# A change to a kernel

A Trainium2 kernel in raw Bass. Each change is traced through the code before it is run; then its result is given, and at the end why.

## The inputs

From the reference program:

~~~python
kernel_name = 'mk_prb_d1_jaxref_r8_4614e4'
~~~

The reference program's inputs, by name, type and shape:

~~~text
L0_attn_inputs: float32 [4, 512, 128]
L0_attn_Wq: float32 [1024, 128]
L0_attn_Wk: float32 [256, 128]
L0_attn_Wv: float32 [256, 128]
L0_attn_Wo: float32 [128, 1024]
L0_attn_q_norm_w: float32 [64]
L0_attn_k_norm_w: float32 [64]
L0_ffn_qweights: int32 [6, 128, 128]
L0_ffn_scales: float32 [6, 128, 8]
L0_ffn_biases: float32 [6, 128]
L0_ffn_lora_a: float32 [6, 32, 128]
L0_ffn_lora_b: float32 [6, 128, 32]
L0_ffn_ln_gamma: float32 [3, 128]
L0_ffn_ln_beta: float32 [3, 128]
~~~

## The kernel

This version passes the check below. Parts that the changes do not touch are left out, as marked.

~~~python
from contextlib import ExitStack
import numpy as np
import concourse.bass as bass
from concourse import mybir
from concourse.alu_op_type import AluOpType as ALU
F32 = mybir.dt.float32
F32R = mybir.dt.float32r
I32 = mybir.dt.int32
ACT = mybir.ActivationFunctionType
AX = mybir.AxisListType
B, L, D = 4, 512, 128
P = 128
NT = L // P
H, KV, DH = 16, 4, 64
HG = H // KV
NV = HG + 1
NQK = NV * DH
NPROJ = NQK + DH
RAW = NPROJ + 1
FB, R, QG = 3, 32, 16
LN_EPS, RMS_EPS = 1e-5, 1e-6
SLOTS = 16
GROUPS = 4
SCRATCH = {0: ("maxrow", 1), 1: ("ffn1", 0), 2: ("turn", 0), 3: ("turn", 1), 4: ("proj", 0), 5: ("proj", 1),
           6: ("proj", 2), 7: ("proj", 3), 8: ("ffn_turn", 0), 9: ("maxrow", 0), 10: ("turn", 2),
           11: ("out_turn", 0), 12: ("out_turn", 1), 13: ("out", 0), 14: ("ffn2", 0), 15: ("final", 0)}
def batch_uses(first, last):
    uses, count = {}, 0
    for g in range(GROUPS):
        for s in range(SLOTS):
            kind, arg = SCRATCH[s]
            if first and g == 0 and 11 <= s <= 13:
                kind, arg = "xn_turn", s - 10
            absent = {
                "ffn1": g == FB, "ffn_turn": g == FB, "ffn2": g == FB,
                "turn": last and g >= 2, "proj": last and g >= 1,
                "out_turn": first and g == 0, "out": first and g == 0, "final": first or g > 0,
                "maxrow": last and g == 3 and arg == 0, "xn_turn": False,
            }[kind]
            if not absent:
                uses[g, s] = (kind, arg, count)
                count += 1
    assert first or last or count % 2 == 0
    return uses, count
class Use:
    def __init__(self, number, batches_before, per_batch):
        self.bank = number % 2
        self.before = number // 2 + batches_before * (per_batch // 2)
def wait(eng, sem, value):
    if not isinstance(value, int) or value > 0:
        eng.wait_ge(sem, value)
def attention_ffn(nc, x, wq, wk, wv, wo, q_w, k_w, qweights, scales, biases, biases_t, lora_a, lora_b_t,
                  gamma_t, beta_t, cos, sin, identity, out):
    with ExitStack() as ctx:
        def sb(name, shape, dt=F32):
            return ctx.enter_context(nc.sbuf_tensor(name, shape, dt))
        def sem(name):
            return ctx.enter_context(nc.semaphore(name))
# ... lines 59 to 67 left out
        raw = [sb(f"raw{i}", [P, NT, RAW]) for i in range(GROUPS)]
        crossed = sb("crossed", [P, NT, NQK])
        rotated = [sb(f"rotated{i}", [P, NT, NQK]) for i in range(2)]
        ss = sb("ss", [P, NT * NV])
        sum_eps = sb("sum_eps", [P, NT * NV])
        rms_rs = sb("rms_rs", [P, NT * NV])
        minus_half = sb("minus_half", [P, NT * NV])
        rms_eps = sb("rms_eps", [P, NT * NV])
        early_ss = [sb(f"early_ss{i}", [P, NT * NV]) for i in range(2)]
        early_sum_eps = [sb(f"early_sum_eps{i}", [P, NT * NV]) for i in range(2)]
        early_rs = [sb(f"early_rs{i}", [P, NT * NV]) for i in range(2)]
        ln_eps = sb("ln_eps", [P, B * NT])
        q_split = [sb(f"q_split{i}", [P, HG, L], F32R) for i in range(GROUPS)]
        q_hi = [sb(f"q_hi{i}", [P, HG, L], F32R) for i in range(GROUPS)]
# ... lines 82 to 102 left out
        f_mv = sb("f_mv", [P, NT, 2])
        f_var = sb("f_var", [P, NT])
        f_rs = sb("f_rs", [P, NT])
        y_t = sb("y_t", [P, L])
        out_tok = sb("out_tok", [P, NT, D])
        def bank(name):
            return ctx.enter_context(nc.psum_tensor(name, [P, 512], F32))
# ... lines 110 to 118 left out
        out_stored = sem("out_stored")
# ... lines 120 to 130 left out
        dve_step = sem("dve_step")
# ... lines 132 to 137 left out
        squared = sem("squared")
        ss_ready = sem("ss_ready")
        x_again = sem("x_again")
        early_squared = sem("early_squared")
        early_ss_ready = sem("early_ss_ready")
        early_rms = sem("early_rms")
# ... lines 144 to 157 left out
        f_agg = sem("f_agg")
        f_varred = sem("f_varred")
        f_rsdone = sem("f_rsdone")
        f_norm = sem("f_norm")
        x_tok = [f.rearrange("p (t d) -> p t d", d=D) for f in (y_t[:], h[1], h[2], h[3])]
        early_crossed = raw[3][:, :, 0:NQK]
        w_qkv = xn_t[:, L:4 * L].rearrange("p (g n) -> p g n", g=KV)
        probs0 = probs[0][:].rearrange("p a b -> p (a b)")
        early_squares = probs0[:, 0:NT * NQK].rearrange("p (t n) -> p t n", n=NQK)
# ... lines 167 to 176 left out
        scale_rep = o_t[:].rearrange("p a b -> p (a b)")[:, 0:2 * FB * D]
        PRO = [("xn_turn", 0)] + [("proj", 0, t) for t in range(NT)]
        PRO += [("proj", m, t) for m in (1, 2) for t in range(NT)] + [("turn", 0, j) for j in range(3)]
        PRO += [("maxrow", 0)] + [("turn", 1, j) for j in range(3)]
        pro = {use: Use(n, 0, 0) for n, use in enumerate(PRO)}
        kinds = {"first": batch_uses(True, False), "mid": batch_uses(False, False), "last": batch_uses(False, True)}
        per_first, per_mid, per_last = (kinds[k][1] for k in ("first", "mid", "last"))
        def use_at(kind, b, g, s):
            use = kinds[kind][0].get((g, s))
            if not use:
                return None
            number = len(PRO) + use[2] + (0 if kind == "first" else per_first)
            return use[0], use[1], Use(number, 0 if kind == "first" else b - 1, per_mid)
# ... lines 190 to 193 left out
        def full(eng, u):
            eng.wait_ge(scratch_full[u.bank], u.before + 1)
            return scratch_ps[u.bank]
        def read(eng, u):
            eng.wait_ge(scratch_free[u.bank], u.before + 1)
        def halves(ap):
            return ap.rearrange("p t (j s d) -> p t j s d", s=2, d=half)
        def batches(eng, body):
            body("first", 0)
            with eng.Fori(1, B - 1) as b:
                body("mid", b)
            body("last", B - 1)
        FFN_LOADS = 3 + D // QG + FB + 3
        half = DH // 2
        ALL = slice(None)
        block = ctx.enter_context(nc.Block())
        @block.sync
        def _(sp):
            def load(dst, src, s):
                sp.dma_start(dst, src).then_inc(s, 16)
# ... lines 214 to 239 left out
            def place_max(u, slot, part):
                read(sp, u)
                sp.dma_start(q_hi[slot][64:65, 2 * part:2 * part + 2, :].bitcast(F32),
                             max_row[part][:].bitcast(F32)).then_inc(max_placed, 16)
            def copy_hi(m, slot, pair):
                sp.wait_ge(hi_ready, m * 6 + 4 + 2 * pair)
                sp.dma_start(q_split[slot][0:64, 2 * pair:2 * pair + 2, :].bitcast(F32),
                             q_hi[slot][0:64, 2 * pair:2 * pair + 2, :].bitcast(F32)).then_inc(hi_copied[pair], 16)
            def body(kind, b):
                for g in range(GROUPS):
                    n = b * GROUPS + g
                    place_max(use_at(kind, b, g, 0)[2], g, 1)
                    if use_at(kind, b, g, 3):
                        copy_hi(n + 2, (g + 2) % GROUPS, 0)
                    if not (kind == "last" and g == 3):
                        place_max(use_at(kind, b, g, 9)[2], (g + 1) % GROUPS, 0)
                    if use_at(kind, b, g, 10):
                        copy_hi(n + 2, (g + 2) % GROUPS, 1)
                    if g == 1 and kind != "first":
                        read(sp, use_at(kind, b, 0, 15)[2])
                        dst = out[B - 2:B - 1] if kind == "last" else out[bass.ds(b - 1, 1)]
                        sp.dma_start(dst.rearrange("o (t p) d -> p (o t) d", p=P), out_tok[:]).then_inc(out_stored, 16)
                    if g == 3 and kind != "first":
                        sp.wait_ge(out_stored, 16 * b)
                        src = x[B - 1:B] if kind == "last" else x[bass.ds(b, 1)]
                        sp.dma_start(out_tok[:], src.rearrange("o (t p) d -> p (o t) d", p=P)).then_inc(x_again, 16)
            sp.dma_start(out_tok[:], x[0].rearrange("(t p) d -> p t d", p=P)).then_inc(x_again, 16)
            copy_hi(0, 0, 0)
            copy_hi(0, 0, 1)
            place_max(pro["maxrow", 0], 0, 0)
            copy_hi(1, 1, 0)
            copy_hi(1, 1, 1)
            batches(sp, body)
            read(sp, epi[3])
            sp.dma_start(out[B - 1].rearrange("(t p) d -> p t d", p=P), out_tok[:]).then_inc(out_stored, 16)
            sp.wait_ge(out_stored, 16 * B)
        @block.gpsimd
        def _(pool):
# ... lines 278 to 283 left out
            def layernorm_power(call, count, tiles):
                pool.wait_ge(ln_agg, count)
                nc.gpsimd.tensor_tensor(ln_var[:, tiles], ln_mv[:, tiles, 1], ln_eps[:, tiles],
                                        ALU.add).then_inc(ln_varred, 1)
                pool.wait_ge(ln_varred, call)
                nc.gpsimd.tensor_tensor(ln_rs[:, tiles], ln_var[:, tiles], minus_half[:, 0:tiles.stop - tiles.start],
                                        ALU.pow).then_inc(ln_rsdone, 1)
            layernorm_power(1, 1, slice(0, NT))
            for m in range(2):
                pool.wait_ge(early_ss_ready, m + 1)
                nc.gpsimd.tensor_tensor(early_sum_eps[m][:], early_ss[m][:], rms_eps[:],
                                        ALU.add).then_inc(early_rms, 1)
                pool.wait_ge(early_rms, 2 * m + 1)
                nc.gpsimd.tensor_tensor(early_rs[m][:], early_sum_eps[m][:], minus_half[:],
                                        ALU.pow).then_inc(early_rms, 1)
            pool.wait_ge(tables_set, 2 * NT)
            def rotate(m, last_two, slot, parity, turned=()):
                r, dst = raw[slot], rotated[parity]
                steps = (m - 2) * 6
                for u in last_two:
                    read(pool, u)
                for u in turned:
                    full(pool, u)
                nc.gpsimd.tensor_tensor(dst[:], r[:, :, 0:NQK], r[:, :, 0:NQK], ALU.mult).then_inc(squared, 1)
                for s in range(2):
                    nc.gpsimd.tensor_tensor(halves(crossed[:])[:, :, :, s, :], halves(r[:, :, 0:NQK])[:, :, :, 1 - s, :],
                                            halves(sin_w[:])[:, :, :, s, :], ALU.mult).then_inc(pool_step, 1)
                pool.wait_ge(ss_ready, m - 1)
                nc.gpsimd.tensor_tensor(sum_eps[:], ss[:], rms_eps[:], ALU.add).then_inc(pool_step, 1)
                nc.gpsimd.tensor_tensor(dst[:], r[:, :, 0:NQK], cos_w[:], ALU.mult).then_inc(pool_step, 1)
                pool.wait_ge(pool_step, steps + 4)
                nc.gpsimd.tensor_tensor(rms_rs[:], sum_eps[:], minus_half[:], ALU.pow).then_inc(pool_step, 1)
                nc.gpsimd.tensor_tensor(dst[:], dst[:], crossed[:], ALU.add).then_inc(pool_step, 1)
                pool.wait_ge(pool_step, steps + 6)
                d3 = dst[:].rearrange("p t (j d) -> p (t j) d", d=DH)
                nc.gpsimd.tensor_tensor(d3, d3, rms_rs[:].unsqueeze(2).to_broadcast([P, NT * NV, DH]),
                                        ALU.mult).then_inc(rotated_ready, 1)
            rotate(2, (pro["proj", 2, NT - 2], pro["proj", 2, NT - 1]), 2, 0, [pro["turn", 0, j] for j in (1, 2)])
            def body(kind, b):
                for g in range(GROUPS):
                    n = b * GROUPS + g
                    if g < FB:
                        k = b * FB + g
                        pool.wait_ge(f_agg, k + 1)
                        nc.gpsimd.tensor_tensor(f_var[:], f_mv[:, :, 1], ln_eps[:, 0:NT], ALU.add).then_inc(f_varred, 1)
                        pool.wait_ge(f_varred, k + 1)
                        nc.gpsimd.tensor_tensor(f_rs[:], f_var[:], minus_half[:, 0:NT], ALU.pow).then_inc(f_rsdone, 1)
                    if kind == "first" and g == 0:
                        layernorm_power(2, 2, slice(NT, B * NT))
                    if use_at(kind, b, g, 7):
                        rotate(n + 3, (use_at(kind, b, g, 6)[2], use_at(kind, b, g, 7)[2]), (g + 3) % GROUPS, (g + 3) % 2)
            batches(pool, body)
        @block.scalar
        def _(act):
            def copy(u, dst, src):
                nc.scalar.activation(dst, full(act, u)[src], ACT.Copy).then_inc(scratch_free[u.bank], 1)
            def copy_raw(u, slot, t):
                copy(u, raw[slot][:, t, 0:NPROJ], (slice(None), slice(0, NPROJ)))
            def round_hi(u, slot, j):
                ps = full(act, u)
                for k in range(2):
                    if j == 0:
                        dst, src = k_hi[slot][64 * k:64 * k + 64, :], ps[64:128, :]
                    else:
                        dst, src = q_hi[slot][0:64, 2 * j - 2 + k, :], ps[64 * k:64 * k + 64, :]
                    nc.scalar.activation(dst, src, ACT.Copy).then_inc(hi_ready, 1)
            def copy_max(u, part, placed):
                wait(act, max_placed, placed)
                copy(u, max_row[part][:], (slice(0, 8), slice(0, P)))
            def exp(n, s):
                j = n * SLOTS + s
                if s % NT == 0:
                    wait(act, pv_full, n * HG + s // NT - 1)
                act.wait_ge(score_full, j + 1)
                nc.scalar.activation(probs[s // NT % 2][:, s % NT, :], score_ps[s % 2][:],
                                     ACT.Exp).then_inc(exp_done, 1)
            def square(m, last_two):
                wait(act, early_ss_ready, m)
                for u in last_two:
                    read(act, u)
                nc.scalar.activation(early_squares, raw[m][:, :, 0:NQK], ACT.Square).then_inc(early_squared, 1)
            def round_w(g):
                nc.scalar.activation(w_hi[:, g, :], w_qkv[:, g, :], ACT.Copy).then_inc(w_hi_ready, 1)
            act.wait_ge(w_in, 16 * 4)
            round_w(0)
            for use in PRO:
                u = pro[use]
                if use[0] == "xn_turn":
                    nc.scalar.activation(xn_hi[:], full(act, u)[:], ACT.Copy).then_inc(xn_hi_ready, 1)
                    copy(u, xn_t[:, 0:L], ALL)
                    for g in range(1, KV):
                        round_w(g)
                elif use[0] == "proj":
                    copy_raw(u, use[1], use[2])
                    if use[1] < 2 and use[2] == NT - 1:
                        square(use[1], [pro["proj", use[1], t] for t in (NT - 2, NT - 1)])
                elif use[0] == "turn":
                    round_hi(u, use[1], use[2])
                else:
                    copy_max(u, 0, 0)
            def body(kind, b):
                for g in range(GROUPS):
                    n = b * GROUPS + g
                    for s in range(SLOTS):
                        exp(n, s)
                        if g == 1 and s == 0 and kind != "last":
                            nc.scalar.activation(xn_hi[:], xn_t[:, bass.ds((b + 1) * L, L)] if kind == "mid" else
                                                 xn_t[:, L:2 * L], ACT.Copy).then_inc(xn_hi_ready, 1)
                        use = use_at(kind, b, g, s)
                        if not use:
                            continue
                        what, arg, u = use
                        if what == "proj":
                            copy_raw(u, (g + 3) % GROUPS, arg)
                        elif what == "turn":
                            round_hi(u, (g + 2) % GROUPS, arg)
                        elif what == "maxrow":
                            copy_max(u, arg, n * 32 + (0 if arg else 16))
                        elif what == "out_turn":
                            copy(u, o_t[:, arg, :], ALL)
                        elif what == "ffn_turn":
                            nc.scalar.activation(act_t, full(act, u)[:], ACT.Gelu, bias=bet[:, g:g + 1],
                                                 scale=gam[:, g:g + 1]).then_inc(scratch_free[u.bank], 1)
                        elif what == "xn_turn":
                            copy(u, xn_t[:, arg * L:(arg + 1) * L], ALL)
                        elif what == "out" and g == 1:
                            copy(u, y_t[:], ALL)
# ... lines 411 to 414 left out
        def _(pe):
            def begin(u):
                wait(pe, scratch_free[u.bank], u.before)
                return scratch_ps[u.bank]
            def turn4(u, tiles):
                ps = begin(u)
                for c in range(NT):
                    last = nc.tensor.transpose(ps[:, c * P:(c + 1) * P], tiles(c), ident[:])
                last.then_inc(scratch_full[u.bank], 1)
# ... lines 424 to 429 left out
            def turn_heads(u, m, parity, j):
                pe.wait_ge(rotated_ready, m + 1)
                lo = NQK - P if j == 0 else (j - 1) * P
                turn4(u, lambda t: rotated[parity][:, t, lo:lo + P])
            def max_tile(m, slot, s, turned=()):
                if s % 8 == 0:
                    pe.wait_ge(hi_copied[s // 8], m * 16 + 16)
                    for u in turned:
                        read(pe, u)
                wait(pe, max_done, m * SLOTS + s - 1)
                nc.tensor.matmul(max_ps[s % 2][:], q_split[slot][:, s // NT, (s % NT) * P:(s % NT + 1) * P],
                                 k_hi[slot][:], start=True, stop=True).then_inc(max_full, 1)
            def max_row_turn(u, m, slot, part):
                pe.wait_ge(max_done, m * SLOTS + 8 * part + 8)
                nc.tensor.transpose(begin(u)[0:8, 0:P], neg_max[slot][:, 8 * part:8 * part + 8],
                                    ident[:]).then_inc(scratch_full[u.bank], 1)
# ... lines 446 to 477 left out
            for use in PRO:
# ... lines 479 to 490 left out
                else:
# ... lines 492 to 494 left out
                            mm = nc.tensor.matmul(pv_ps[i // 4][:, i % 4 * D:(i % 4 + 1) * D], la[:, i, :],
                                                  lb[:, i, :], start=True, stop=True)
                        mm.then_inc(lora_ready, 1)
                    turn_heads(u, use[1], use[1] % 2, use[2])
                    if use[1] == 1:
                        max_tile(0, 0, 8 + use[2], turned)
            for s in range(8 + 3, SLOTS):
                max_tile(0, 0, s, turned)
            pe.wait_ge(w_o_in, 16)
            pe.wait_ge(w_lo_ready, KV)
            def body(kind, b):
                for g in range(GROUPS):
                    n = b * GROUPS + g
                    for s in range(SLOTS):
# ... lines 509 to 511 left out
                        if what == "proj":
                            pe.wait_ge(xn_cur_ready, b + (1 if g == 0 else 2))
                            project(u, (g + 3) % GROUPS, arg)
                        elif what == "turn":
                            turn_heads(u, n + 2, g % 2, arg)
                        elif what == "maxrow" and arg == 1:
                            max_row_turn(u, n, g, 1)
                        elif what == "maxrow":
                            max_row_turn(u, n + 1, (g + 1) % GROUPS, 0)
# ... lines 521 to 545 left out
                        elif what == "final":
                            read(pe, use_at(kind, b, 0, 13)[2])
                            turn4(u, lambda t: y_t[:, t * P:(t + 1) * P])
                        if not (kind == "last" and g == 3):
                            max_tile(n + 1, (g + 1) % GROUPS, s)
                        hd = s // NT - 1
                        if hd >= 0:
# ... lines 553 to 564 left out
        def _(dve):
            def x_stats(b):
                dve.wait_ge(x_in[b], 16)
                for t in range(b * NT, (b + 1) * NT):
                    last = nc.vector.bn_stats(ln_stats[:, t, :], x_tok[b][:, t - b * NT, :])
                last.then_inc(ln_stat, 1)
            def x_aggregate(b):
                dve.wait_ge(ln_stat, b + 1)
                for t in range(b * NT, (b + 1) * NT):
                    last = nc.vector.bn_aggr(ln_mv[:, t, :], ln_stats[:, t, :])
                return last
            def x_norm(b):
                dve.wait_ge(ln_rsdone, 1 if b == 0 else 2)
                for t in range(b * NT, (b + 1) * NT):
                    last = nc.vector.tensor_scalar(x_tok[b][:, t - b * NT, :], x_tok[b][:, t - b * NT, :], ln_mv[:, t, 0:1],
                                                   ln_rs[:, t:t + 1], ALU.subtract, ALU.mult)
                last.then_inc(xn_tok_ready, 1)
            def sum_squares(m, parity):
                dve.wait_ge(squared, m - 1)
                nc.vector.tensor_reduce(ss[:], rotated[parity][:].rearrange("p t (j d) -> p (t j) d", d=DH), AX.X,
                                        ALU.add).then_inc(ss_ready, 1)
            def sum_squares_early(m):
                dve.wait_ge(early_squared, m + 1)
                nc.vector.tensor_reduce(early_ss[m][:], early_squares.rearrange("p t (j d) -> p (t j) d", d=DH), AX.X,
                                        ALU.add).then_inc(early_ss_ready, 1)
            def split(u, m, slot, j):
                ps = full(dve, u)
                dve.wait_ge(hi_ready, m * 6 + 2 * j + 2)
                if j == 0:
                    last = nc.vector.tensor_tensor(k_lo[slot][0:64, :], ps[64:128, :],
                                                   k_hi[slot][0:64, :].bitcast(F32), ALU.subtract)
                else:
                    for k in range(2):
                        head = 2 * j - 2 + k
                        last = nc.vector.tensor_tensor(q_split[slot][64:128, head, :], ps[64 * k:64 * k + 64, :],
                                                       q_hi[slot][0:64, head, :].bitcast(F32), ALU.subtract)
                last.then_inc(scratch_free[u.bank], 1)
            def reduce_max(m, slot, s):
                dve.wait_ge(max_full, m * SLOTS + s + 1)
                nc.vector.tensor_reduce(neg_max[slot][:, s:s + 1], max_ps[s % 2][:], AX.X, ALU.max,
                                        negate=True).then_inc(max_done, 1)
# ... lines 606 to 617 left out
            def split_xn(b, xn):
                dve.wait_ge(xn_hi_ready, b + 1)
                nc.vector.tensor_tensor(xn_lo[:], xn, xn_hi[:].bitcast(F32), ALU.subtract).then_inc(xn_cur_ready, 1)
            def add_out(u, before=None):
                if before:
                    read(dve, before)
                nc.vector.tensor_tensor(y_t[:], full(dve, u)[:], y_t[:], ALU.add).then_inc(scratch_free[u.bank], 1)
            def final_rows(u, b):
                dve.wait_ge(x_again, b * 16)
                rows = out_tok[:].rearrange("p t d -> p (t d)")
                nc.vector.tensor_tensor(rows, full(dve, u)[:], rows, ALU.add).then_inc(scratch_free[u.bank], 1)
            def rotate(m):
                r, dst = raw[m], rotated[m]
                nc.vector.tensor_tensor(dst[:], r[:, :, 0:NQK], cos_w[:], ALU.mult)
                for s in range(2):
                    last = nc.vector.tensor_tensor(
                        halves(early_crossed)[:, :, :, s, :], halves(r[:, :, 0:NQK])[:, :, :, 1 - s, :],
                        halves(sin_w[:])[:, :, :, s, :], ALU.mult)
                last.then_inc(dve_step, 1)
                dve.wait_ge(dve_step, 2 * m + 1)
                nc.vector.tensor_tensor(dst[:], dst[:], early_crossed, ALU.add).then_inc(dve_step, 1)
                dve.wait_ge(dve_step, 2 * m + 2)
                dve.wait_ge(early_rms, 2 * m + 2)
                d3 = dst[:].rearrange("p t (j d) -> p (t j) d", d=DH)
                nc.vector.tensor_tensor(d3, d3, early_rs[m][:].unsqueeze(2).to_broadcast([P, NT * NV, DH]),
                                        ALU.mult).then_inc(rotated_ready, 1)
            for i in range(GROUPS):
                nc.vector.memset(k_lo[i][64:65, :].bitcast(F32), 1.0)
            x_stats(0)
            x_aggregate(0).then_inc(ln_agg, 1)
            x_norm(0)
            split_w(0)
# ... lines 650 to 656 left out
                    nc.vector.tensor_tensor(dst[:, t, :].rearrange("p (j d) -> p j d", d=DH), w,
                                            tab[:, t, :].unsqueeze(1).to_broadcast([P, NV, DH]),
                                            ALU.mult).then_inc(tables_set, 1)
            sum_squares_early(0)
            for u in (pro["proj", 0, NT - 2], pro["proj", 0, NT - 1]):
                read(dve, u)
            dve.wait_ge(tables_set, 2 * NT)
            rotate(0)
            sum_squares_early(1)
            dve.wait_ge(ffn_in, 16 * FFN_LOADS)
            nc.vector.tensor_scalar(deq_w, q_int, 1.0 / 7.5, -1.0, ALU.mult, ALU.add).then_inc(deq, 1)
            dve.wait_ge(deq, 1)
            nc.vector.tensor_tensor(deq_w, deq_w, scale_rep, ALU.mult).then_inc(deq, 1)
            for j in range(3):
                split(pro["turn", 0, j], 0, 0, j)
            for s in range(8):
                reduce_max(0, 0, s)
            for u in (pro["proj", 1, NT - 2], pro["proj", 1, NT - 1]):
                read(dve, u)
            rotate(1)
            sum_squares(2, 0)
            dve.wait_ge(deq, 2)
            dve.wait_ge(lora_ready, 1)
            w_flat = w_ffn[:].rearrange("p i o -> p (i o)")
            nc.vector.tensor_tensor(w_flat[:, 0:4 * D], deq_w[:, 0:4 * D], pv_ps[0][:], ALU.add)
            nc.vector.tensor_tensor(w_flat[:, 4 * D:6 * D], deq_w[:, 4 * D:6 * D], pv_ps[1][:, 0:2 * D],
                                    ALU.add).then_inc(w_ffn_ready, 1)
            for j in range(3):
                split(pro["turn", 1, j], 1, 1, j)
                reduce_max(0, 0, 8 + j)
            for s in range(8 + 3, SLOTS):
                reduce_max(0, 0, s)
            def body(kind, b):
                for g in range(GROUPS):
                    n = b * GROUPS + g
                    for s in range(SLOTS):
# ... lines 693 to 696 left out
                            nc.vector.tensor_copy(h[0], xn_t[:, bass.ds(b * L, L)] if kind == "mid" else
                                                  xn_t[:, b * L:(b + 1) * L]).then_inc(h0_ready, 1)
                        if g == 1 and s == 0 and kind != "last":
                            split_xn(b + 1, xn_t[:, bass.ds((b + 1) * L, L)] if kind == "mid" else xn_t[:, L:2 * L])
                        if kind == "first" and g == 0 and s in (1, 3, 5):
                            x_stats((s + 1) // 2)
                        if kind == "first" and g == 0 and s in (2, 4, 6):
                            last = x_aggregate(s // 2)
                            if s == 6:
                                last.then_inc(ln_agg, 1)
                        if kind == "first" and g == 0 and s in (9, 10, 11):
                            x_norm(s - 8)
                        if g < FB and s == 4:
                            dve.wait_ge(f_rsdone, b * FB + g + 1)
                            for t in range(NT):
                                last = nc.vector.tensor_scalar(y_tok[:, t, :], y_tok[:, t, :], f_mv[:, t, 0:1],
                                                               f_rs[:, t:t + 1], ALU.subtract, ALU.mult)
                            last.then_inc(f_norm, 1)
                        if s == 10 and use_at(kind, b, g, 7):
                            sum_squares(n + 3, (g + 3) % 2)
                        what, arg, u = use_at(kind, b, g, s) or (None, None, None)
                        if what == "turn":
                            split(u, n + 2, (g + 2) % GROUPS, arg)
                        elif what == "ffn1":
                            k = b * FB + g + 1
                            nc.vector.tensor_tensor(y_tok[:], full(dve, u)[:].rearrange("p (t d) -> p t d", d=D),
                                                    bias_row[:, g, :].unsqueeze(1).to_broadcast([P, NT, D]),
                                                    ALU.add).then_inc(scratch_free[u.bank], 1)
                            read(dve, u)
                            for t in range(NT):
# ... lines 727 to 741 left out
                        if g == 2 and s == 15:
                            read(dve, use_at(kind, b, 2, 13)[2])
                            read(dve, use_at(kind, b, 2, 14)[2])
                            nc.vector.tensor_tensor(y_t[:], y_t[:], h[FB], ALU.add).then_inc(streams_joined, 1)
                        if what == "ffn1":
                            dve.wait_ge(f_stat, k)
                        if not (kind == "last" and g == 3):
                            reduce_max(n + 1, (g + 1) % GROUPS, s)
                        if what == "ffn1":
                            for t in range(NT):
                                last = nc.vector.bn_aggr(f_mv[:, t, :], f_stats[:, t, :])
                            last.then_inc(f_agg, 1)
            batches(dve, body)
            for head in (B * H - 2, B * H - 1):
# ... lines 756 to 758 left out
def kernel(**inputs):
# ... lines 760 to 780 left out
    aps = {name: nc.dram_tensor(name, a.shape, mybir.dt.from_np(a.dtype), kind="ExternalInput").ap()
           for name, a in arrays.items()}
    out = nc.dram_tensor("out", (B, L, D), F32, kind="ExternalOutput").ap()
# ... lines 784 to 787 left out
~~~

## The check

Each version is built for the chip and then run in the instruction-level simulator with its race detector on. The run must end, and the outputs must be finite and agree with the reference within bounds. A version can fail by a data race, a semaphore race, a deadlock, NaN or inf, wrong values, a read of memory that it has not written, or a refusal by the build. The simulator fills memory that was never written with NaN and refuses most reads of bytes that still belong to an earlier tile.

## Change 1, to the kernel above

~~~diff
--- before.py
+++ after.py
@@ -24,19 +24,24 @@
 SCRATCH = {0: ("maxrow", 1), 1: ("ffn1", 0), 2: ("turn", 0), 3: ("turn", 1), 4: ("proj", 0), 5: ("proj", 1),
            6: ("proj", 2), 7: ("proj", 3), 8: ("ffn_turn", 0), 9: ("maxrow", 0), 10: ("turn", 2),
            11: ("out_turn", 0), 12: ("out_turn", 1), 13: ("out", 0), 14: ("ffn2", 0), 15: ("final", 0)}
+STEP_0 = {0: ("turn_1", 0), 1: ("ffn1", 0), 2: ("turn_1", 1), 3: ("turn_1", 2), 4: ("maxrow", 1), 5: ("proj", 0),
+          6: ("proj", 1), 7: ("proj", 2), 8: ("proj", 3), 9: ("ffn_turn", 0), 10: ("turn", 0), 11: ("maxrow", 0),
+          12: ("turn", 1), 13: ("turn", 2), 14: ("ffn2", 0), 15: ("xn_turn", 1)}
+STEP_0_MAX = {s: [(0, 8 + 2 * s), (0, 9 + 2 * s)] for s in range(4)}
+STEP_0_MAX.update({s: [(1, 2 * s - 12), (1, 2 * s - 11)] for s in range(6, 14)})
 def batch_uses(first, last):
     uses, count = {}, 0
     for g in range(GROUPS):
         for s in range(SLOTS):
-            kind, arg = SCRATCH[s]
-            if first and g == 0 and 11 <= s <= 13:
-                kind, arg = "xn_turn", s - 10
+            step_0 = first and g == 0
+            kind, arg = STEP_0[s] if step_0 else SCRATCH[s]
+            if first and s == 15 and g in (1, 2):
+                kind, arg = "xn_turn", g + 1
             absent = {
                 "ffn1": g == FB, "ffn_turn": g == FB, "ffn2": g == FB,
-                "turn": last and g >= 2, "proj": last and g >= 1,
-                "out_turn": first and g == 0, "out": first and g == 0, "final": first or g > 0,
-                "maxrow": last and g == 3 and arg == 0, "xn_turn": False,
-            }[kind]
+                "turn": last and g >= 2, "proj": last and g >= 1, "final": first or g > 0,
+                "maxrow": last and g == 3 and arg == 0,
+            }.get(kind, False)
             if not absent:
                 uses[g, s] = (kind, arg, count)
                 count += 1
@@ -73,9 +78,9 @@
         rms_rs = sb("rms_rs", [P, NT * NV])
         minus_half = sb("minus_half", [P, NT * NV])
         rms_eps = sb("rms_eps", [P, NT * NV])
-        early_ss = [sb(f"early_ss{i}", [P, NT * NV]) for i in range(2)]
-        early_sum_eps = [sb(f"early_sum_eps{i}", [P, NT * NV]) for i in range(2)]
-        early_rs = [sb(f"early_rs{i}", [P, NT * NV]) for i in range(2)]
+        early_ss = sb("early_ss", [P, NT * NV])
+        early_sum_eps = sb("early_sum_eps", [P, NT * NV])
+        early_rs = sb("early_rs", [P, NT * NV])
         ln_eps = sb("ln_eps", [P, B * NT])
         q_split = [sb(f"q_split{i}", [P, HG, L], F32R) for i in range(GROUPS)]
         q_hi = [sb(f"q_hi{i}", [P, HG, L], F32R) for i in range(GROUPS)]
@@ -159,7 +164,7 @@
         f_varred = sem("f_varred")
         f_rsdone = sem("f_rsdone")
         f_norm = sem("f_norm")
-        x_tok = [f.rearrange("p (t d) -> p t d", d=D) for f in (y_t[:], h[1], h[2], h[3])]
+        x_tok = [f.rearrange("p (t d) -> p t d", d=D) for f in (y_t[:], h[1], h[3], out_tok[:].rearrange("p t d -> p (t d)"))]
         early_crossed = raw[3][:, :, 0:NQK]
         w_qkv = xn_t[:, L:4 * L].rearrange("p (g n) -> p g n", g=KV)
         probs0 = probs[0][:].rearrange("p a b -> p (a b)")
@@ -177,7 +182,7 @@
         scale_rep = o_t[:].rearrange("p a b -> p (a b)")[:, 0:2 * FB * D]
         PRO = [("xn_turn", 0)] + [("proj", 0, t) for t in range(NT)]
         PRO += [("proj", m, t) for m in (1, 2) for t in range(NT)] + [("turn", 0, j) for j in range(3)]
-        PRO += [("maxrow", 0)] + [("turn", 1, j) for j in range(3)]
+        PRO += [("maxrow", 0)]
         pro = {use: Use(n, 0, 0) for n, use in enumerate(PRO)}
         kinds = {"first": batch_uses(True, False), "mid": batch_uses(False, False), "last": batch_uses(False, True)}
         per_first, per_mid, per_last = (kinds[k][1] for k in ("first", "mid", "last"))
@@ -245,30 +250,40 @@
                 sp.wait_ge(hi_ready, m * 6 + 4 + 2 * pair)
                 sp.dma_start(q_split[slot][0:64, 2 * pair:2 * pair + 2, :].bitcast(F32),
                              q_hi[slot][0:64, 2 * pair:2 * pair + 2, :].bitcast(F32)).then_inc(hi_copied[pair], 16)
+            def slot(kind, b, g, s):
+                return use_at(kind, b, g, s)[2]
             def body(kind, b):
                 for g in range(GROUPS):
                     n = b * GROUPS + g
-                    place_max(use_at(kind, b, g, 0)[2], g, 1)
+                    if kind == "first" and g == 0:
+                        copy_hi(1, 1, 0)
+                        copy_hi(1, 1, 1)
+                        place_max(slot(kind, b, 0, 4), 0, 1)
+                        place_max(slot(kind, b, 0, 11), 1, 0)
+                        copy_hi(2, 2, 0)
+                        copy_hi(2, 2, 1)
+                        continue
+                    place_max(slot(kind, b, g, 0), g, 1)
                     if use_at(kind, b, g, 3):
                         copy_hi(n + 2, (g + 2) % GROUPS, 0)
                     if not (kind == "last" and g == 3):
-                        place_max(use_at(kind, b, g, 9)[2], (g + 1) % GROUPS, 0)
+                        place_max(slot(kind, b, g, 9), (g + 1) % GROUPS, 0)
                     if use_at(kind, b, g, 10):
                         copy_hi(n + 2, (g + 2) % GROUPS, 1)
                     if g == 1 and kind != "first":
-                        read(sp, use_at(kind, b, 0, 15)[2])
+                        read(sp, slot(kind, b, 0, 15))
                         dst = out[B - 2:B - 1] if kind == "last" else out[bass.ds(b - 1, 1)]
                         sp.dma_start(dst.rearrange("o (t p) d -> p (o t) d", p=P), out_tok[:]).then_inc(out_stored, 16)
-                    if g == 3 and kind != "first":
-                        sp.wait_ge(out_stored, 16 * b)
-                        src = x[B - 1:B] if kind == "last" else x[bass.ds(b, 1)]
+                    if g == 3:
+                        if kind == "first":
+                            read(sp, slot(kind, b, 2, 15))
+                        else:
+                            sp.wait_ge(out_stored, 16 * b)
+                        src = x[bass.ds(b, 1)] if kind == "mid" else x[b:b + 1]
                         sp.dma_start(out_tok[:], src.rearrange("o (t p) d -> p (o t) d", p=P)).then_inc(x_again, 16)
-            sp.dma_start(out_tok[:], x[0].rearrange("(t p) d -> p t d", p=P)).then_inc(x_again, 16)
             copy_hi(0, 0, 0)
             copy_hi(0, 0, 1)
             place_max(pro["maxrow", 0], 0, 0)
-            copy_hi(1, 1, 0)
-            copy_hi(1, 1, 1)
             batches(sp, body)
             read(sp, epi[3])
             sp.dma_start(out[B - 1].rearrange("(t p) d -> p t d", p=P), out_tok[:]).then_inc(out_stored, 16)
@@ -289,17 +304,14 @@
                 nc.gpsimd.tensor_tensor(ln_rs[:, tiles], ln_var[:, tiles], minus_half[:, 0:tiles.stop - tiles.start],
                                         ALU.pow).then_inc(ln_rsdone, 1)
             layernorm_power(1, 1, slice(0, NT))
-            for m in range(2):
-                pool.wait_ge(early_ss_ready, m + 1)
-                nc.gpsimd.tensor_tensor(early_sum_eps[m][:], early_ss[m][:], rms_eps[:],
-                                        ALU.add).then_inc(early_rms, 1)
-                pool.wait_ge(early_rms, 2 * m + 1)
-                nc.gpsimd.tensor_tensor(early_rs[m][:], early_sum_eps[m][:], minus_half[:],
-                                        ALU.pow).then_inc(early_rms, 1)
+            pool.wait_ge(early_ss_ready, 1)
+            nc.gpsimd.tensor_tensor(early_sum_eps[:], early_ss[:], rms_eps[:], ALU.add).then_inc(early_rms, 1)
+            pool.wait_ge(early_rms, 1)
+            nc.gpsimd.tensor_tensor(early_rs[:], early_sum_eps[:], minus_half[:], ALU.pow).then_inc(early_rms, 1)
             pool.wait_ge(tables_set, 2 * NT)
-            def rotate(m, last_two, slot, parity, turned=()):
+            def rotate(m, last_two, slot, parity, turned=(), between=None):
                 r, dst = raw[slot], rotated[parity]
-                steps = (m - 2) * 6
+                steps = (m - 1) * 6
                 for u in last_two:
                     read(pool, u)
                 for u in turned:
@@ -308,9 +320,11 @@
                 for s in range(2):
                     nc.gpsimd.tensor_tensor(halves(crossed[:])[:, :, :, s, :], halves(r[:, :, 0:NQK])[:, :, :, 1 - s, :],
                                             halves(sin_w[:])[:, :, :, s, :], ALU.mult).then_inc(pool_step, 1)
-                pool.wait_ge(ss_ready, m - 1)
+                pool.wait_ge(ss_ready, m)
                 nc.gpsimd.tensor_tensor(sum_eps[:], ss[:], rms_eps[:], ALU.add).then_inc(pool_step, 1)
                 nc.gpsimd.tensor_tensor(dst[:], r[:, :, 0:NQK], cos_w[:], ALU.mult).then_inc(pool_step, 1)
+                if between:
+                    between()
                 pool.wait_ge(pool_step, steps + 4)
                 nc.gpsimd.tensor_tensor(rms_rs[:], sum_eps[:], minus_half[:], ALU.pow).then_inc(pool_step, 1)
                 nc.gpsimd.tensor_tensor(dst[:], dst[:], crossed[:], ALU.add).then_inc(pool_step, 1)
@@ -318,20 +332,24 @@
                 d3 = dst[:].rearrange("p t (j d) -> p (t j) d", d=DH)
                 nc.gpsimd.tensor_tensor(d3, d3, rms_rs[:].unsqueeze(2).to_broadcast([P, NT * NV, DH]),
                                         ALU.mult).then_inc(rotated_ready, 1)
-            rotate(2, (pro["proj", 2, NT - 2], pro["proj", 2, NT - 1]), 2, 0, [pro["turn", 0, j] for j in (1, 2)])
+            def ffn_power(k):
+                pool.wait_ge(f_agg, k + 1)
+                nc.gpsimd.tensor_tensor(f_var[:], f_mv[:, :, 1], ln_eps[:, 0:NT], ALU.add).then_inc(f_varred, 1)
+                pool.wait_ge(f_varred, k + 1)
+                nc.gpsimd.tensor_tensor(f_rs[:], f_var[:], minus_half[:, 0:NT], ALU.pow).then_inc(f_rsdone, 1)
+            rotate(1, (pro["proj", 1, NT - 2], pro["proj", 1, NT - 1]), 1, 1)
+            rotate(2, (pro["proj", 2, NT - 2], pro["proj", 2, NT - 1]), 2, 0, [pro["turn", 0, j] for j in (1, 2)],
+                   between=lambda: ffn_power(0))
+            layernorm_power(2, 2, slice(NT, B * NT))
             def body(kind, b):
                 for g in range(GROUPS):
                     n = b * GROUPS + g
-                    if g < FB:
-                        k = b * FB + g
-                        pool.wait_ge(f_agg, k + 1)
-                        nc.gpsimd.tensor_tensor(f_var[:], f_mv[:, :, 1], ln_eps[:, 0:NT], ALU.add).then_inc(f_varred, 1)
-                        pool.wait_ge(f_varred, k + 1)
-                        nc.gpsimd.tensor_tensor(f_rs[:], f_var[:], minus_half[:, 0:NT], ALU.pow).then_inc(f_rsdone, 1)
-                    if kind == "first" and g == 0:
-                        layernorm_power(2, 2, slice(NT, B * NT))
+                    step_0 = kind == "first" and g == 0
+                    if g < FB and not step_0:
+                        ffn_power(b * FB + g)
+                    proj = (7, 8) if step_0 else (6, 7)
                     if use_at(kind, b, g, 7):
-                        rotate(n + 3, (use_at(kind, b, g, 6)[2], use_at(kind, b, g, 7)[2]), (g + 3) % GROUPS, (g + 3) % 2)
+                        rotate(n + 3, [use_at(kind, b, g, s)[2] for s in proj], (g + 3) % GROUPS, (g + 3) % 2)
             batches(pool, body)
         @block.scalar
         def _(act):
@@ -358,7 +376,6 @@
                 nc.scalar.activation(probs[s // NT % 2][:, s % NT, :], score_ps[s % 2][:],
                                      ACT.Exp).then_inc(exp_done, 1)
             def square(m, last_two):
-                wait(act, early_ss_ready, m)
                 for u in last_two:
                     read(act, u)
                 nc.scalar.activation(early_squares, raw[m][:, :, 0:NQK], ACT.Square).then_inc(early_squared, 1)
@@ -375,7 +392,7 @@
                         round_w(g)
                 elif use[0] == "proj":
                     copy_raw(u, use[1], use[2])
-                    if use[1] < 2 and use[2] == NT - 1:
+                    if use[1] == 0 and use[2] == NT - 1:
                         square(use[1], [pro["proj", use[1], t] for t in (NT - 2, NT - 1)])
                 elif use[0] == "turn":
                     round_hi(u, use[1], use[2])
@@ -387,6 +404,8 @@
                     for s in range(SLOTS):
                         exp(n, s)
                         if g == 1 and s == 0 and kind != "last":
+                            if kind == "first":
+                                read(act, use_at(kind, b, 0, 15)[2])
                             nc.scalar.activation(xn_hi[:], xn_t[:, bass.ds((b + 1) * L, L)] if kind == "mid" else
                                                  xn_t[:, L:2 * L], ACT.Copy).then_inc(xn_hi_ready, 1)
                         use = use_at(kind, b, g, s)
@@ -397,6 +416,8 @@
                             copy_raw(u, (g + 3) % GROUPS, arg)
                         elif what == "turn":
                             round_hi(u, (g + 2) % GROUPS, arg)
+                        elif what == "turn_1":
+                            round_hi(u, 1, arg)
                         elif what == "maxrow":
                             copy_max(u, arg, n * 32 + (0 if arg else 16))
                         elif what == "out_turn":
@@ -495,11 +516,7 @@
                             mm = nc.tensor.matmul(pv_ps[i // 4][:, i % 4 * D:(i % 4 + 1) * D], la[:, i, :],
                                                   lb[:, i, :], start=True, stop=True)
                         mm.then_inc(lora_ready, 1)
-                    turn_heads(u, use[1], use[1] % 2, use[2])
-                    if use[1] == 1:
-                        max_tile(0, 0, 8 + use[2], turned)
-            for s in range(8 + 3, SLOTS):
-                max_tile(0, 0, s, turned)
+                    turn_heads(u, 0, 0, use[2])
             pe.wait_ge(w_o_in, 16)
             pe.wait_ge(w_lo_ready, KV)
             def body(kind, b):
@@ -514,6 +531,8 @@
                             project(u, (g + 3) % GROUPS, arg)
                         elif what == "turn":
                             turn_heads(u, n + 2, g % 2, arg)
+                        elif what == "turn_1":
+                            turn_heads(u, 1, 1, arg)
                         elif what == "maxrow" and arg == 1:
                             max_row_turn(u, n, g, 1)
                         elif what == "maxrow":
@@ -546,7 +565,10 @@
                         elif what == "final":
                             read(pe, use_at(kind, b, 0, 13)[2])
                             turn4(u, lambda t: y_t[:, t * P:(t + 1) * P])
-                        if not (kind == "last" and g == 3):
+                        if kind == "first" and g == 0:
+                            for m, tile in STEP_0_MAX.get(s, []):
+                                max_tile(m, m, tile, [use_at(kind, b, 0, t)[2] for t in (0, 2, 3)] if m else turned)
+                        elif not (kind == "last" and g == 3):
                             max_tile(n + 1, (g + 1) % GROUPS, s)
                         hd = s // NT - 1
                         if hd >= 0:
@@ -580,12 +602,12 @@
                                                    ln_rs[:, t:t + 1], ALU.subtract, ALU.mult)
                 last.then_inc(xn_tok_ready, 1)
             def sum_squares(m, parity):
-                dve.wait_ge(squared, m - 1)
+                dve.wait_ge(squared, m)
                 nc.vector.tensor_reduce(ss[:], rotated[parity][:].rearrange("p t (j d) -> p (t j) d", d=DH), AX.X,
                                         ALU.add).then_inc(ss_ready, 1)
-            def sum_squares_early(m):
-                dve.wait_ge(early_squared, m + 1)
-                nc.vector.tensor_reduce(early_ss[m][:], early_squares.rearrange("p t (j d) -> p (t j) d", d=DH), AX.X,
+            def sum_squares_early():
+                dve.wait_ge(early_squared, 1)
+                nc.vector.tensor_reduce(early_ss[:], early_squares.rearrange("p t (j d) -> p (t j) d", d=DH), AX.X,
                                         ALU.add).then_inc(early_ss_ready, 1)
             def split(u, m, slot, j):
                 ps = full(dve, u)
@@ -626,20 +648,20 @@
                 dve.wait_ge(x_again, b * 16)
                 rows = out_tok[:].rearrange("p t d -> p (t d)")
                 nc.vector.tensor_tensor(rows, full(dve, u)[:], rows, ALU.add).then_inc(scratch_free[u.bank], 1)
-            def rotate(m):
-                r, dst = raw[m], rotated[m]
+            def rotate_0():
+                r, dst = raw[0], rotated[0]
                 nc.vector.tensor_tensor(dst[:], r[:, :, 0:NQK], cos_w[:], ALU.mult)
                 for s in range(2):
                     last = nc.vector.tensor_tensor(
                         halves(early_crossed)[:, :, :, s, :], halves(r[:, :, 0:NQK])[:, :, :, 1 - s, :],
                         halves(sin_w[:])[:, :, :, s, :], ALU.mult)
                 last.then_inc(dve_step, 1)
-                dve.wait_ge(dve_step, 2 * m + 1)
+                dve.wait_ge(dve_step, 1)
                 nc.vector.tensor_tensor(dst[:], dst[:], early_crossed, ALU.add).then_inc(dve_step, 1)
-                dve.wait_ge(dve_step, 2 * m + 2)
-                dve.wait_ge(early_rms, 2 * m + 2)
+                dve.wait_ge(dve_step, 2)
+                dve.wait_ge(early_rms, 2)
                 d3 = dst[:].rearrange("p t (j d) -> p (t j) d", d=DH)
-                nc.vector.tensor_tensor(d3, d3, early_rs[m][:].unsqueeze(2).to_broadcast([P, NT * NV, DH]),
+                nc.vector.tensor_tensor(d3, d3, early_rs[:].unsqueeze(2).to_broadcast([P, NT * NV, DH]),
                                         ALU.mult).then_inc(rotated_ready, 1)
             for i in range(GROUPS):
                 nc.vector.memset(k_lo[i][64:65, :].bitcast(F32), 1.0)
@@ -657,12 +679,12 @@
                     nc.vector.tensor_tensor(dst[:, t, :].rearrange("p (j d) -> p j d", d=DH), w,
                                             tab[:, t, :].unsqueeze(1).to_broadcast([P, NV, DH]),
                                             ALU.mult).then_inc(tables_set, 1)
-            sum_squares_early(0)
+            sum_squares_early()
             for u in (pro["proj", 0, NT - 2], pro["proj", 0, NT - 1]):
                 read(dve, u)
             dve.wait_ge(tables_set, 2 * NT)
-            rotate(0)
-            sum_squares_early(1)
+            rotate_0()
+            sum_squares(1, 1)
             dve.wait_ge(ffn_in, 16 * FFN_LOADS)
             nc.vector.tensor_scalar(deq_w, q_int, 1.0 / 7.5, -1.0, ALU.mult, ALU.add).then_inc(deq, 1)
             dve.wait_ge(deq, 1)
@@ -671,21 +693,14 @@
                 split(pro["turn", 0, j], 0, 0, j)
             for s in range(8):
                 reduce_max(0, 0, s)
-            for u in (pro["proj", 1, NT - 2], pro["proj", 1, NT - 1]):
-                read(dve, u)
-            rotate(1)
-            sum_squares(2, 0)
             dve.wait_ge(deq, 2)
             dve.wait_ge(lora_ready, 1)
             w_flat = w_ffn[:].rearrange("p i o -> p (i o)")
             nc.vector.tensor_tensor(w_flat[:, 0:4 * D], deq_w[:, 0:4 * D], pv_ps[0][:], ALU.add)
             nc.vector.tensor_tensor(w_flat[:, 4 * D:6 * D], deq_w[:, 4 * D:6 * D], pv_ps[1][:, 0:2 * D],
                                     ALU.add).then_inc(w_ffn_ready, 1)
-            for j in range(3):
-                split(pro["turn", 1, j], 1, 1, j)
-                reduce_max(0, 0, 8 + j)
-            for s in range(8 + 3, SLOTS):
-                reduce_max(0, 0, s)
+            for later in range(1, B):
+                x_stats(later)
             def body(kind, b):
                 for g in range(GROUPS):
                     n = b * GROUPS + g
@@ -698,25 +713,27 @@
                                                   xn_t[:, b * L:(b + 1) * L]).then_inc(h0_ready, 1)
                         if g == 1 and s == 0 and kind != "last":
                             split_xn(b + 1, xn_t[:, bass.ds((b + 1) * L, L)] if kind == "mid" else xn_t[:, L:2 * L])
-                        if kind == "first" and g == 0 and s in (1, 3, 5):
-                            x_stats((s + 1) // 2)
-                        if kind == "first" and g == 0 and s in (2, 4, 6):
-                            last = x_aggregate(s // 2)
-                            if s == 6:
+                        if kind == "first" and g == 0 and s in (2, 3, 4):
+                            last = x_aggregate(s - 1)
+                            if s == 4:
                                 last.then_inc(ln_agg, 1)
-                        if kind == "first" and g == 0 and s in (9, 10, 11):
-                            x_norm(s - 8)
+                        if kind == "first" and s == 13 and g < B - 1:
+                            x_norm(g + 1)
                         if g < FB and s == 4:
                             dve.wait_ge(f_rsdone, b * FB + g + 1)
                             for t in range(NT):
                                 last = nc.vector.tensor_scalar(y_tok[:, t, :], y_tok[:, t, :], f_mv[:, t, 0:1],
                                                                f_rs[:, t:t + 1], ALU.subtract, ALU.mult)
                             last.then_inc(f_norm, 1)
-                        if s == 10 and use_at(kind, b, g, 7):
+                        if kind == "first" and g == 0 and s == 1:
+                            sum_squares(2, 0)
+                        if s == (11 if kind == "first" and g == 0 else 10) and use_at(kind, b, g, 7):
                             sum_squares(n + 3, (g + 3) % 2)
                         what, arg, u = use_at(kind, b, g, s) or (None, None, None)
                         if what == "turn":
                             split(u, n + 2, (g + 2) % GROUPS, arg)
+                        elif what == "turn_1":
+                            split(u, 1, 1, arg)
                         elif what == "ffn1":
                             k = b * FB + g + 1
                             nc.vector.tensor_tensor(y_tok[:], full(dve, u)[:].rearrange("p (t d) -> p t d", d=D),
@@ -745,7 +762,10 @@
                             nc.vector.tensor_tensor(y_t[:], y_t[:], h[FB], ALU.add).then_inc(streams_joined, 1)
                         if what == "ffn1":
                             dve.wait_ge(f_stat, k)
-                        if not (kind == "last" and g == 3):
+                        if kind == "first" and g == 0:
+                            for m, tile in STEP_0_MAX.get(s, []):
+                                reduce_max(m, m, tile)
+                        elif not (kind == "last" and g == 3):
                             reduce_max(n + 1, (g + 1) % GROUPS, s)
                         if what == "ffn1":
                             for t in range(NT):
~~~

### Trace

1. Hunks in diff order.
 - `STEP_0`, `STEP_0_MAX` and `batch_uses` give the first step of batch 0 its own slot table. `xn_turn` 1, 2, 3 move to slot 15 of g=0, 1, 2.
 - `early_ss`, `early_sum_eps`, `early_rs` become single buffers.
 - `x_tok` becomes `y_t`, `h[1]`, `h[3]`, `out_tok`.
 - `PRO` loses the three `("turn", 1, j)` uses.
 - SP: `copy_hi(1, …)` moves into the body, and the `x[0]` reload of `out_tok` moves to g=3 of the first batch.
 - Pool: `rotate(1)` is new there, `steps` and `ss_ready` are rebased, `ffn_power(0)` runs between parts of `rotate(2)`.
 - ACT: one early square, a `read` before the `xn_hi` copy, a `turn_1` case.
 - PE: `turn_1` and the `STEP_0_MAX` tiles.
 - DVE: `rotate_0`, `sum_squares` rebased, `x_stats` of batches 1–3 before the loop, `x_aggregate` at s=2, 3, 4, `x_norm(g+1)` at s=13.

2. Scratch numbering. `PRO` now has 1+4+8+3+1 = 17 entries. Step 0 has 16 uses, all present, so its numbers are 17..32: slot 0 in bank 1, slot 14 (number 31) in bank 1, slot 15 (number 32) in bank 0, slot 13 (number 30) in bank 0. `use_at` derives every later number from `len(PRO)` and `per_first`, and `per_mid` is asserted even. Each use is produced by PE and consumed in the same order by the printed loops. The counters agree.

3. Does pool's new order deadlock with DVE? DVE issues `rotate_0()`, then `sum_squares(1, 1)`, waiting `squared` ≥ 1. Pool's `rotate(1)` produces this after `early_rms` reaches 2 and `tables_set` is complete. Neither needs a later DVE step.
 `rotate(2)` increments `squared` to 2, and DVE answers at step 0, s=1, with `sum_squares(2, 0)`. Then `between` waits `f_agg` ≥ 1, which DVE increments at the end of that same slot. At s=4 DVE waits `f_rsdone` ≥ 1, supplied by `ffn_power(0)`. No cycle appears.
 `pool_step`: `rotate(1)` has steps=0 and waits 4 then 6; `rotate(2)` has steps=6 and waits 10 then 12; m=3 waits 16 then 18. Each rotate makes six increments, so these match.

4. Can `ss` be overwritten early? `sum_squares(2, 0)` waits `squared` ≥ 2. Pool issues that square after `pool.wait_ge(pool_step, steps + 4)` of `rotate(1)`, which covers `sum_eps` reading `ss`. Closed. `rotated[0]` is overwritten by `rotate(2)` only after `full` on turns 0/1 and 0/2, the last reads by PE of batch step 0's rotation.

5. Max tiles of step 0. Slots 0..3 carry tiles 8..15 of m=0, slots 6..13 tiles 0..15 of m=1: at s=6, 2·6−12 = 0; at s=13, 14 and 15. DVE uses the same table. PE tile (0, 8) needs `hi_copied[1]` ≥ 16, supplied before the loop by `copy_hi(0, 0, 1)`. Tile (1, 0) needs `hi_copied[0]` ≥ 32, from `copy_hi(1, 1, 0)` after `hi_ready` ≥ 10, which `turn_1` gives at slots 0 and 2. `maxrow` 1 at slot 4 needs `max_done` ≥ 16, reached after slot 3. `maxrow` 0 at slot 11 needs `max_done` ≥ 24; by slot 10 DVE has done tiles 0..9 of m=1. These close.

6. `out_tok` as the token buffer of batch 3. Its last use there is the turn at g=2, s=15. SP's g=3 branch does `read(sp, slot(kind, b, 2, 15))` before loading `x[0]`, and ACT releases that use only after copying the transpose's PSUM. The old load at the top is gone. `x_again` reaches 16 after batch 0 and `final_rows` waits `b * 16` = 16 in batch 1. Ordered.

7. `xn_t` columns L:2L are written by ACT's `copy` of `xn_turn` 1 at g=0, s=15. ACT at g=1, s=0 waits `read(act, use_at(kind, b, 0, 15)[2])`, then writes `xn_hi`; DVE's `split_xn` waits `xn_hi_ready`. Closed by that `read`.

8. How long must the token buffers live now? Before the change, batches 1, 2, 3 sat in `h[1]`, `h[2]`, `h[3]` and were turned at s=11, 12, 13 of g=0, before `ffn2` at s=14. Now batch 1 is still in `h[1]`, `x_norm(1)` rewrites it in place on DVE at g=0, s=13, and PE turns it at g=0, s=15. Is `h[1]` used by something else between?
 The feed-forward chain starts from `nc.vector.tensor_copy(h[0], xn_t…)` and ends in `h[FB]` = `h[3]`, which DVE adds to `y_t` at g=2, s=15 after `read(dve, use_at(kind, b, 2, 14)[2])`, the release of the third `ffn2`. There are `FB` = 3 stages, so stage g takes `h[g]` to `h[g+1]`, with the result taken from the `ffn2` scratch bank at slot 14. The exact evacuation line of `ffn2` is among those left out; the chain's two ends and the wait on use (2, 14) are printed. On that reading stage 0 writes `h[1]` at g=0, s=14, after `x_norm(1)` and before the turn's place in the program.

9. Is that write ordered with the PE transposes reading `x_tok[1]`? The `ffn2` evacuation follows the `ffn2` matmul, which PE issues at s=14. At s=15 PE calls `begin(u)` for number 32, in bank 0, which waits for use 30 (slot 13) in the same bank. Slot 14 is number 31, in bank 1, so its release is not required. `xn_tok_ready` is incremented by `x_norm(1)` at s=13, also before the evacuation. `STEP_0_MAX` has no entry at s=14 or 15, so `max_done` gives no later tie. The score and PV tiles follow `exp_done` from ACT, not this write, as far as printed names show. The Trainium skill's architecture page states that engines run in parallel and meet only through semaphores. So the stage-0 write of `h[1]` and the PE read of `h[1]` are unordered. If the write lands first, the transpose also gets feed-forward data in place of batch 1's normalised tokens.

10. The other two assignments under the same test. Batch 2 in `h[3]` is turned at g=1, s=15, and `h[3]` becomes a stage result only at g=2, s=14: safe. Batch 3 in `out_tok` was closed in step 6. Batch 0 in `y_t` is turned in the prologue. Only batch 1 overlaps a live stage output; `h[2]`, not written until g=1, s=14, is left without tokens.

11. Weighing. Counters, slots, DMA reuse and Pool order close. The fault is `x_tok[1]` = `h[1]`, whose life now crosses the `ffn2` output of stage 0. No printed wait orders PE's read against that write, so the race detector should report it before any output comparison. Wrong values for batch 1 come second, should an unseen line order the write ahead of the read. The forecast is a data race on `h[1]` at the end of the first step.

Verdict before the run: it fails with a data race (chance of passing: 9 in 100).

### Result

The version failed with a data race.

~~~text
RaceCondition: Single-core race (core 0)
WRITE(h) without proper synchronization with prior op READ(h) which is PE instruction #215, but this WRITE is only synchronized with PE instructions through #208.
Prior Instruction I-1966 :  PE Matmult wait:S[scratch_free0]>=16 out=[dt.float32@scratch_ps0_set:[[512, 128], [1, 128]]] in=[dt.float32@ident_set:[[128, 128], [1, 128]], dt.float32@h_set+512:[[2048, 128], [1, 128]]] start_tensor_calc=True stop_tensor_calc=True is_transpose=True tile_size=(128, 128) tile_position=(0, 0) 
Current Instruction I-5037 : DVE TensorScalarPtr wait:S[scratch_full1]>=16 out=[dt.float32@h_set+512:[[2048, 128], [1, 512]]] in=[dt.float32@scratch_ps1_set:[[512, 128], [1, 512]], dt.float32@bias_col_set+1:[[6, 128], [1, 1]], dt.float32@h_set:[[2048, 128], [1, 512]]] op0=AluOpType.add reverse0=False op1=AluOpType.add reverse1=False apply_transpose=False is_tensor_scalar_addr=False is_scalar_tensor_tensor=True is_tensor_tensor_scan=False negate_second_output=False  update:S[scratch_free1]++1
~~~

## Trying a fix

Step 9 found this fault. The READ is PE's use 32 (`scratch_free0` >= 16), the WRITE is DVE's use 31 (`scratch_full1` >= 16), and `h_set+512` in both is `h[1]`. Batch 1 needs a buffer outside stage 0's output; `h[2]` is free until stage 1.

~~~diff
--- before.py
+++ after.py
@@ -165,5 +165,5 @@
         f_rsdone = sem("f_rsdone")
         f_norm = sem("f_norm")
-        x_tok = [f.rearrange("p (t d) -> p t d", d=D) for f in (y_t[:], h[1], h[3], out_tok[:].rearrange("p t d -> p (t d)"))]
+        x_tok = [f.rearrange("p (t d) -> p t d", d=D) for f in (y_t[:], h[2], h[3], out_tok[:].rearrange("p t d -> p (t d)"))]
         early_crossed = raw[3][:, :, 0:NQK]
         w_qkv = xn_t[:, L:4 * L].rearrange("p (g n) -> p g n", g=KV)
~~~

Batch 1 leaves `h[2]` at g=0, s=15. Stage 1 should write `h[2]` only at g=1, s=14, after DVE waits for a later PE increment in `scratch_full`, which orders the write behind the transposes. No counter or allocation changes. The earlier kernel already kept tokens in `h[2]`, so a clash with a left-out prologue alias is unlikely. The remaining risk is a second fault that the race hid. Chance of passing: 91 in 100.

The patched version passed the check.

The pass confirms that moving batch 1 to `h[2]` closes the reported race (not run on a chip). It cures the fault, adds no wait and gives up no part of the change: the turn stays at slot 15 and batch 3 stays in `out_tok`. That `h[2]` is free until stage 1 was stated outright but inferred from left-out lines; the pass agrees with it.

## Why change 1 failed

The deciding rule, from the Trainium skill's architecture page, is that engines meet only through semaphores.

In the passing kernel the turn stood at s=11, ahead of `ffn2`. Matmuls complete in program order, as the skill's TensorE page states, so the full count for `ffn2` covered that read. On a chip the turn would read wrong tokens if DVE wrote before PE read (not run).

The trace in hindsight. Steps 8 and 9 decided it. Both rested on the left-out `ffn2` evacuation. The message settles that it reads a scratch bank, adds `h[0]` and writes `h[1]`; it does not show the DVE slot. The opposite order, in which the turn gets feed-forward data, was not shown by the run.

The closed doubts on counters, `out_tok` and `xn_t` agree with the pass of the patched version, which changes only the one buffer.

To carry over. When a staged read is moved later in a kernel that lends a buffer to it, recheck which stage writes that buffer, and whether the write's waits still cover the moved read: by counting the read itself, by counting a later instruction that completes after it in order, or through a chain of waits.
